# A change to a kernel

A Trainium2 kernel in Tile. Each change is traced through the code before it is run; then its result is given, and at the end why.

## The inputs

From the reference program:

~~~python
kernel_name = 'mk_adj_preln_d2_adj_1024_4aee23'
def setup_inputs(seed: int = 0):
    np.random.seed(seed)
    _w = jnp.asarray
    def _rec_inputs():
        import jax
        import jax.numpy as jnp
        _gk = jax.random.key(seed)
        x = -0.0003929 + 0.9999 * jax.random.normal(jax.random.fold_in(_gk, 1), (32, 512, 1024), jnp.float32)
        _a = jax.random.bernoulli(jax.random.fold_in(_gk, 2), 0.015625, (512, 512))
        _a = jnp.logical_or(_a, jnp.swapaxes(_a, -1, -2))
        _a = jnp.logical_or(_a, jnp.eye(512, dtype=bool))
        _af = _a.astype(jnp.float32)
        _af = _af * jax.random.uniform(jax.random.fold_in(_gk, 3), (512, 512), jnp.float32, 0.05, 0.198159)
        adj = _af
        return x, adj
    x, adj = _rec_inputs()
    def _L0_gnn_setup():
        import jax, jax.numpy as jnp
        import numpy as np
        NEG_SLOPE = 0.01
        key = jax.random.key(seed)
        k1, k2, k3, k4, k5 = jax.random.split(key, 5)
        B, C, N, O = (32, 512, 1024, 512)
        x = jax.random.normal(k1, (B, C, N), dtype=jnp.float32)
        wq = jax.random.normal(k2, (C,), dtype=jnp.float32) * (1.0 / np.sqrt(C))
        wk = jax.random.normal(k3, (C,), dtype=jnp.float32) * (1.0 / np.sqrt(C))
        wm = jax.random.normal(k4, (O, C), dtype=jnp.float32) * (1.0 / np.sqrt(C))
        bm = jax.random.normal(k5, (O,), dtype=jnp.float32) * 0.01
        return {'x': x, 'wq': wq, 'wk': wk, 'wm': wm, 'bm': bm}
    _L0_gnn_all = _L0_gnn_setup()
    _L0_gnn_in = {k: v for k, v in _L0_gnn_all.items() if k in ('wq', 'wk', 'bm', )}
    del _L0_gnn_all
    def _L1_gnn_setup():
        import jax, jax.numpy as jnp
        import numpy as np
        DIM = 199
        K_HOP = 3
        def _khop_support(n, k):
            A = np.eye(n, dtype=np.float64)
            idx = np.arange(n)
            A[idx, (idx + 1) % n] = 1.0
            A[(idx + 1) % n, idx] = 1.0
            S = np.linalg.matrix_power(A, k)
            return (S > 0).astype(np.float32)
        key = jax.random.key(seed)
        kx, kk = jax.random.split(key)
        batch, n, f = (256, DIM, 1024)
        x = jax.random.normal(kx, (batch, n, f), dtype=jnp.float32)
        support = jnp.asarray(_khop_support(n, K_HOP))
        limit = float(np.sqrt(6.0 / (n + n)))
        kernel = jax.random.uniform(kk, (n, n), minval=-limit, maxval=limit, dtype=jnp.float32)
        bias = jnp.zeros((f,), dtype=jnp.float32)
        return {'x': x, 'support': support, 'kernel': kernel, 'bias': bias}
    _L1_gnn_all = _L1_gnn_setup()
    _L1_gnn_in = {k: v for k, v in _L1_gnn_all.items() if k in ('bias', )}
    del _L1_gnn_all
    return {
        "x": x,
        "adj": adj,
        "L0_gnn_wq": _L0_gnn_in["wq"],
        "L0_gnn_wk": _L0_gnn_in["wk"],
        "L0_gnn_bm": _L0_gnn_in["bm"],
        "L1_gnn_bias": _L1_gnn_in["bias"],
    }
~~~

## The kernel

This version passes the check below.

~~~python
from contextlib import ExitStack
import concourse.bass as bass
import concourse.tile as tile
from concourse import mybir
from concourse.bass import ts
from concourse.masks import make_identity, make_lower_triangular, make_upper_triangular
from concourse._compat import with_exitstack
F32 = mybir.dt.float32
BF16 = mybir.dt.bfloat16
U32 = mybir.dt.uint32
AF = mybir.ActivationFunctionType
ALU = mybir.AluOpType
AX = mybir.AxisListType
P = 128
HALF = 512
SLOPE = 0.01
EPS = 1e-5
DATA = 126
PAIRS = 63
QUAD = 32
ROUND = 12582912.0
FAR = -1.0e30
ORDER = (4, 3, 5, 2, 6, 1, 7, 0, 8)
DONE = mybir.DependencyInfo(mybir.DependencyClass.Sync, mybir.DependencyReason.DATA)
@with_exitstack
def kernel_body(
    ctx: ExitStack,
    tc: tile.TileContext,
    x: bass.AP,
    adj: bass.AP,
    wq: bass.AP,
    wk: bass.AP,
    bm: bass.AP,
    bias: bass.AP,
    out: bass.AP,
):
    nc = tc.nc
    B, C, N = x.shape
    NC = C // P
    NN = N // P
    NH = N // HALF
    NB = N // DATA + 1
    NQ = N * QUAD // P
    W = C + 1
    HP = P // 2
    const = ctx.enter_context(tc.tile_pool(name="const", bufs=1))
    xp = ctx.enter_context(tc.tile_pool(name="xp", bufs=7))
    yp = ctx.enter_context(tc.tile_pool(name="yp", bufs=7))
    hp = ctx.enter_context(tc.tile_pool(name="hp", bufs=NC))
    vp = ctx.enter_context(tc.tile_pool(name="vp", bufs=6))
    vsp = ctx.enter_context(tc.tile_pool(name="vsp", bufs=5))
    tp = ctx.enter_context(tc.tile_pool(name="tp", bufs=3))
    gp = ctx.enter_context(tc.tile_pool(name="gp", bufs=4))
    wp = ctx.enter_context(tc.tile_pool(name="wp", bufs=1))
    sp = ctx.enter_context(tc.tile_pool(name="sp", bufs=2))
    dr = ctx.enter_context(tc.tile_pool(name="dr", bufs=1, space=bass.MemoryType.DRAM))
    ps = ctx.enter_context(tc.tile_pool(name="ps", bufs=2, space=bass.MemoryType.PSUM))
    ps_s = ctx.enter_context(tc.tile_pool(name="ps_s", bufs=1, space=bass.MemoryType.PSUM))
    adjn = gp.tile([P, NC, C], F32, tag="G", name="adjn")
    nc.sync.dma_start(adjn, adj.rearrange("(r p) c -> p r c", p=P))
    wqk = const.tile([P, NC, QUAD], F32, name="wqk")
    nc.vector.memset(wqk, 0.0)
    nc.scalar.dma_start(wqk[:, :, 0], wq.rearrange("(c p) -> p c", p=P))
    nc.scalar.dma_start(wqk[:, :, 1], wk.rearrange("(c p) -> p c", p=P))
    bm_sb = const.tile([P, NC], F32, name="bm_sb")
    nc.scalar.dma_start(bm_sb, bm.rearrange("(c p) -> p c", p=P))
    bias_sb = const.tile([P, N], F32, name="bias_sb")
    nc.scalar.dma_start(bias_sb, bias.partition_broadcast(P))
    ident = const.tile([P, P], F32, name="ident")
    make_identity(nc, ident)
    before = const.tile([P, P], F32, name="before")
    make_lower_triangular(nc, before, diag=False)
    low = const.tile([P, P], F32, name="low")
    make_lower_triangular(nc, low, diag=True)
    up = const.tile([P, P], F32, name="up")
    make_upper_triangular(nc, up, diag=False)
    mask_a = const.tile([P, HP], F32, name="mask_a")
    nc.vector.tensor_copy(mask_a[0:HP, :], before[0:HP, 0:HP])
    nc.vector.tensor_copy(mask_a[HP:P, :], low[HP:P, HP:P])
    mask_b = const.tile([P, HP], F32, name="mask_b")
    nc.vector.tensor_copy(mask_b[0:HP, :], up[0:HP, 0:HP])
    nc.vector.tensor_copy(mask_b[HP:P, :], up[HP:P, HP:P])
    nc.vector.memset(mask_b[:, 0:1], 1.0)
    ones = const.tile([P, P], F32, name="ones")
    nc.vector.memset(ones, 1.0)
    eps_sb = const.tile([P, 1], F32, name="eps_sb")
    nc.vector.memset(eps_sb, EPS)
    nbm = const.tile([P, NC], F32, name="nbm")
    nc.vector.tensor_scalar(nbm, bm_sb, -1.0, None, ALU.mult)
    vds = [dr.tile([NB * P, W], F32, name=f"vd_{i}") for i in range(2)]
    tds = [dr.tile([NB * HP, 3 * W], F32, name=f"td_{i}") for i in range(2)]
    qds = [dr.tile([P // QUAD, NQ], F32, name=f"qd_{i}") for i in range(2)]
    pad = vp.tile([P, W], F32, tag="v", name="pad")
    nc.vector.memset(pad, 0.0)
    nc.vector.memset(pad[:, C : C + 1], FAR)
    for i in range(2):
        for h in range(NB):
            nc.sync.dma_start(vds[i][ts(h, P), :], pad)
    wmT = const.tile([P, NC, C], F32, name="wmT")
    for c in range(NC):
        pt = ps.tile([P, HALF], F32, tag="mm", name=f"pt_{c}")
        for o in range(NC):
            nc.tensor.transpose(pt[:, ts(o, P)], adjn[:, o, ts(c, P)], ident)
        nc.vector.tensor_copy(wmT[:, c, :], pt)
    wsq = const.tile([P, NC, C], F32, name="wsq")
    nc.gpsimd.tensor_tensor(wsq, adjn, adjn, ALU.mult)
    steps = []
    def at(t, f, *args):
        steps.append((t, len(steps), f, args))
    class Batch:
        pass
    def load(s, c):
        t = xp.tile([P, N], F32, tag="x", name=f"x_{s.b}_{c}")
        nc.sync.dma_start(t, x[s.b, ts(c, P), :])
        s.x[c] = t
    def reload(s, c):
        t = yp.tile([P, N], F32, tag="y", name=f"y_{s.b}_{c}")
        nc.sync.dma_start(t, x[s.b, ts(c, P), :])
        s.x[c] = t
    def shift(s, c):
        nc.gpsimd.tensor_scalar(s.x[c], s.x[c], bm_sb[:, c : c + 1], 1.0, ALU.add, ALU.mult)
    def stats(s, layer, c):
        if c == 0:
            s.mv = sp.tile([P, NC, 2], F32, tag=f"mv{layer}", name=f"mv{layer}_{s.b}")
        st = sp.tile([P, NH, 6], F32, tag=f"st{layer}", name=f"st{layer}_{s.b}_{c}")
        for i in range(NH):
            nc.vector.bn_stats(st[:, i, :], s.x[c][:, ts(i, HALF)])
        nc.vector.bn_aggr(s.mv[:, c, :], st.rearrange("p i s -> p (i s)"))
    def norm(s, layer):
        std = sp.tile([P, NC], F32, tag=f"std{layer}", name=f"std{layer}_{s.b}")
        nc.scalar.activation(std, s.mv[:, :, 1], AF.Sqrt, bias=eps_sb)
        s.rstd = sp.tile([P, NC], F32, tag=f"rstd{layer}", name=f"rstd{layer}_{s.b}")
        nc.vector.reciprocal(s.rstd, std)
        s.nmr = sp.tile([P, NC], F32, tag=f"nmr{layer}", name=f"nmr{layer}_{s.b}")
        nc.vector.scalar_tensor_tensor(s.nmr, s.mv[:, :, 0], -1.0, s.rstd, ALU.mult, ALU.mult)
        s.h = []
    def relu(s, layer, c):
        h = s.x[c]
        if layer == 1:
            h = hp.tile([P, N], F32, tag="h", name=f"h_{s.b}_{c}")
        nc.scalar.activation(
            h, s.x[c], AF.Relu, bias=s.nmr[:, c : c + 1], scale=s.rstd[:, c : c + 1]
        )
        s.h.append(h)
        if layer == 1:
            nc.gpsimd.tensor_tensor(s.x[c], s.x[c], bias_sb, ALU.add)
    def scores(s):
        pq = ps_s.tile([P, NQ], F32, tag="small", name=f"pq_{s.b}")
        for c in range(NC):
            for g in range(P // QUAD):
                nc.tensor.matmul(
                    pq[ts(g, QUAD), :], wqk[:, c, :], s.h[c][:, ts(g, NQ)],
                    start=(c == 0), stop=(c == NC - 1),
                )
        s.qr = sp.tile([P, NQ], F32, tag="qr", name=f"qr_{s.b}", bufs=1)
        nc.vector.tensor_copy(s.qr, pq)
        qd = qds[s.b % 2]
        nc.sync.dma_start(qd, s.qr[0:P:QUAD, :])
        s.qrow = wp.tile([P, N], F32, tag="qrow", name=f"qrow_{s.b}")
        nc.sync.dma_start(s.qrow, qd.rearrange("g n -> (g n)").partition_broadcast(P))
    def columns(s):
        pr = ps_s.tile([P, NQ // P, P], F32, tag="small", name=f"pr_{s.b}")
        for i in range(NQ // P):
            nc.tensor.transpose(pr[:, i, :], s.qr[:, ts(i, P)], ident)
        s.qk = sp.tile([P, 2, NN], F32, tag="qk", name=f"qk_{s.b}")
        for t in range(2):
            nc.vector.tensor_copy(
                s.qk[:, t, :].rearrange("p (g i) -> p g i", i=NQ // P),
                pr.rearrange("p i (g r) -> p g i r", r=QUAD)[:, :, :, t],
            )
    def factors(s):
        qmax = sp.tile([P, 1], F32, tag="qmax", name=f"qmax_{s.b}")
        nc.vector.tensor_reduce(qmax, s.qrow, AX.X, ALU.max)
        s.nq = sp.tile([P, 2], F32, tag="nq", name=f"nq_{s.b}")
        nc.vector.tensor_scalar(s.nq[:, 0:1], qmax, -1.0, None, ALU.mult)
        nc.vector.tensor_scalar(s.nq[:, 1:2], qmax, -SLOPE, None, ALU.mult)
        s.top = sp.tile([P, NN], F32, tag="top", name=f"top_{s.b}")
        nc.vector.tensor_scalar(s.top, s.qk[:, 1, :], qmax, 0.0, ALU.add, ALU.max)
        s.B = sp.tile([P, NN], F32, tag="B", name=f"B_{s.b}", bufs=4)
        nc.scalar.activation(s.B, s.top, AF.Exp, scale=SLOPE - 1.0)
        s.cnt = sp.tile([P, 3, NN], F32, tag="cnt", name=f"cnt_{s.b}")
        s.sgn = sp.tile([P, NN], F32, tag="sgn", name=f"sgn_{s.b}")
    def rank(s, j):
        qc = s.qk[:, 0, j : j + 1]
        junk = wp.tile([P, N], BF16, tag="junk", name=f"junk_{s.b}_{j}")
        first = 0.0
        if j:
            nc.vector.tensor_scalar(
                junk[:, 0 : j * P], s.qrow[:, 0 : j * P], qc, None, ALU.is_le, ALU.add,
                accum_out=s.cnt[:, 0, j : j + 1],
            )
            first = s.cnt[:, 0, j : j + 1]
        nc.vector.tensor_scalar(
            junk[:, j * P :], s.qrow[:, j * P :], qc, first, ALU.is_lt, ALU.add,
            accum_out=s.cnt[:, 1, j : j + 1],
        )
        nc.vector.scalar_tensor_tensor(
            junk[:, ts(j, P)], s.qrow[:, ts(j, P)], qc, before, ALU.is_equal, ALU.mult,
            accum_out=s.cnt[:, 2, j : j + 1],
        )
    def lower(s, j):
        junk = wp.tile([P, N], BF16, tag="junk2", name=f"junk2_{s.b}_{j}")
        nc.scalar.activation(
            junk, s.qrow, AF.Sign, bias=s.qk[:, 1, j : j + 1], accum_out=s.sgn[:, j : j + 1]
        )
    def pairs(rk, name, s):
        n = rk.shape[1]
        pair = sp.tile([P, n], F32, tag=f"pair{name}", name=f"pair{name}_{s.b}")
        nc.vector.tensor_scalar(pair, rk, 0.5, -0.25, ALU.mult, ALU.add)
        nc.vector.tensor_scalar(pair, pair, ROUND, -ROUND, ALU.add, ALU.add)
        block = sp.tile([P, n], F32, tag=f"block{name}", name=f"block{name}_{s.b}")
        nc.vector.tensor_scalar(
            block, pair, 1.0 / PAIRS, 0.5 / PAIRS - 0.5, ALU.mult, ALU.add
        )
        nc.vector.tensor_scalar(block, block, ROUND, -ROUND, ALU.add, ALU.add)
        return pair, block
    def to_rows(s, i):
        n = NN // 2
        j = slice(i * n, i * n + n)
        rk = sp.tile([P, n], F32, tag="rk", name=f"rk_{s.b}_{i}")
        nc.vector.tensor_tensor(rk, s.cnt[:, 1, j], s.cnt[:, 2, j], ALU.add)
        pair, block = pairs(rk, "q", s)
        nc.vector.tensor_scalar(rk, rk, float(HP), 1.0, ALU.mult, ALU.add)
        nc.vector.scalar_tensor_tensor(rk, pair, 1.0 - P, rk, ALU.mult, ALU.add)
        s.idx[i] = sp.tile([P, n], U32, tag="idx", name=f"idx_{s.b}_{i}", bufs=4)
        nc.vector.scalar_tensor_tensor(s.idx[i], block, HP + 1.0, rk, ALU.mult, ALU.add)
    def from_rows(s):
        rk = sp.tile([P, NN], F32, tag="rk2", name=f"rk2_{s.b}")
        nc.vector.tensor_scalar(rk, s.sgn, -0.5, N / 2.0, ALU.mult, ALU.add)
        nc.vector.tensor_scalar(rk, rk, ROUND, -ROUND, ALU.add, ALU.add)
        pair, block = pairs(rk, "r", s)
        s.idg = sp.tile([P, NN], U32, tag="idg", name=f"idg_{s.b}", bufs=3)
        nc.vector.scalar_tensor_tensor(s.idg, pair, 1.0, block, ALU.add, ALU.add)
        nc.vector.scalar_tensor_tensor(rk, pair, -2.0, rk, ALU.mult, ALU.add)
        s.arg = sp.tile([P, 2, NN], F32, tag="arg", name=f"arg_{s.b}", bufs=3)
        nc.vector.tensor_scalar(s.arg[:, 0, :], rk, SLOPE - 1.0, 1.0, ALU.mult, ALU.add)
        nc.vector.tensor_tensor(rk, rk, s.top, ALU.mult)
        nc.vector.tensor_scalar(rk, rk, SLOPE - 1.0, None, ALU.mult)
        nc.vector.scalar_tensor_tensor(
            s.arg[:, 1, :], s.arg[:, 0, :], s.nq[:, 0:1], rk, ALU.mult, ALU.add
        )
    def value(s, j):
        pv = ps.tile([P, HALF], F32, tag="mm", name=f"pv_{s.b}_{j}")
        for c in range(NC):
            nc.tensor.matmul(
                pv, s.h[c][:, ts(j, P)], wmT[:, c, :], start=(c == 0), stop=(c == NC - 1)
            )
        s.pv[j] = pv
    def spread(s, j):
        v = vp.tile([P, W], F32, tag="v", name=f"v_{s.b}_{j}")
        nc.scalar.copy(v[:, 0:C], s.pv.pop(j))
        s.v[j] = v
    def scatter(s, j):
        v = s.v.pop(j)
        nc.gpsimd.tensor_copy(v[:, C:W], s.qk[:, 0, j : j + 1])
        i = nc.gpsimd.indirect_dma_start(
            vds[s.b % 2][:, :],
            bass.IndirectOffsetOnAxis(ap=s.idx[j // 4][:, j % 4 : j % 4 + 1], axis=0),
            v[:, :], None,
        )
        for k in s.sc:
            tc.declare_no_dep(
                i.ins, k, query=mybir.DependencyQuery.ANY_SYNC, reason="ranks differ, so rows do"
            )
        s.sc.append(i.ins)
    def fetch(s):
        for i in range(0, NB, 3):
            t = vsp.tile([P, 3, W], F32, tag="vs", name=f"vs_{s.b}_{i}")
            for n in range(3):
                h = ORDER[i + n]
                s.vs[h] = t[:, n, :]
                d = nc.sync.dma_start(t[:, n, :], vds[s.b % 2][ts(h, P), :])
                for k in s.sc:
                    tc.add_manual_dep(d.ins, k.name, DONE, reason="any of them may hold a row")
    def keep(s):
        td = tds[s.b % 2]
        for h in range(NB):
            nc.sync.dma_start(td[ts(h, HP), 2 * W :], s.vs[h][0:HP, :])
    def weights(s):
        q = sp.tile([P, 2, NB], F32, tag="q", name=f"q_{s.b}")
        for h in range(NB):
            nc.vector.tensor_copy(q[:, 0, h : h + 1], s.vs[h][:, C:W])
            nc.vector.tensor_copy(q[:, 1, NB - 1 - h : NB - h], s.vs[h][:, C:W])
        s.w = sp.tile([P, 2, NB], F32, tag="w", name=f"w_{s.b}")
        nc.scalar.activation(s.w[:, 0, :], q[:, 0, :], AF.Exp, bias=s.nq[:, 0:1])
        nc.scalar.activation(
            s.w[:, 1, :], q[:, 1, :], AF.Exp, bias=s.nq[:, 1:2], scale=SLOPE
        )
        e = sp.tile([P, 2, NB], F32, tag="e", name=f"e_{s.b}")
        nc.vector.memset(e, 0.0)
        for h in range(NB - 2, -1, -1):
            nc.vector.tensor_tensor(
                e[:, :, h : h + 1], e[:, :, h + 1 : h + 2], s.w[:, :, h + 1 : h + 2], ALU.add
            )
        pd = ps_s.tile([P, NB], F32, tag="small", name=f"pd_{s.b}")
        for k, mask in enumerate((mask_a, mask_b)):
            nc.tensor.matmul(pd[ts(k, HP), :], mask, s.w[:, k, :], start=True, stop=False)
            nc.tensor.matmul(
                pd[ts(k, HP), :], ones[:, 0:HP], e[:, k, :], start=False, stop=True
            )
        s.den = sp.tile([P, NB], F32, tag="den", name=f"den_{s.b}")
        nc.vector.tensor_copy(s.den, pd)
    def stationary(s, i):
        s.sm[i] = []
        for k, (mask, row) in enumerate(((mask_a, 0), (mask_b, HP))):
            m = sp.tile([P, HP], F32, tag="sm", name=f"sm_{s.b}_{i}_{k}", bufs=6)
            nc.vector.tensor_scalar(
                m, mask, s.w[:, k, NB - 1 - i : NB - i], ident[:, row : row + 1],
                ALU.mult, ALU.add,
            )
            s.sm[i].append(m)
    def scan(s, i):
        p = ps.tile([P, C], F32, tag="sc", name=f"sc_{s.b}_{i}", bufs=3)
        for k, h in enumerate((NB - 1 - i, i)):
            nc.tensor.matmul(
                p[ts(k, HP), :], s.sm[i][k], s.vs[h][:, 0:C], start=True, stop=True
            )
        s.sm.pop(i)
        s.pt[i] = p
    def sums(s, i):
        p = s.pt.pop(i)
        ha, hb = NB - 1 - i, i
        if i < NB - 1:
            nc.scalar.copy(s.vs[ha - 1][0:1, 0:C], p[0:1, :])
            nc.scalar.copy(s.vs[hb + 1][HP : HP + 1, 0:C], p[HP : HP + 1, :])
        t = tp.tile([P, W], F32, tag="t", name=f"t_{s.b}_{i}")
        nc.scalar.copy(t[:, 0:C], p)
        nc.vector.tensor_copy(t[:, C:W], s.den[:, ha : ha + 1])
        td = tds[s.b % 2]
        nc.sync.dma_start(td[ts(ha, HP), 0:W], t[0:HP, :])
        nc.sync.dma_start(td[ts(hb, HP), W : 2 * W], t[HP:P, :])
    def gather(s, j):
        if j % 2 == 0:
            s.g[j // 2] = gp.tile([P, 2, 3 * W], F32, tag="G", name=f"g_{s.b}_{j // 2}")
        nc.gpsimd.indirect_dma_start(
            s.g[j // 2][:, j % 2, :], None,
            tds[s.b % 2][:, :], bass.IndirectOffsetOnAxis(ap=s.idg[:, j : j + 1], axis=0),
        )
    def share(s, i):
        g = s.g[i]
        js = slice(2 * i, 2 * i + 2)
        cf = sp.tile([P, 3, 2], F32, tag="cf", name=f"cf_{s.b}_{i}")
        c = cf[:, 2, :]
        nc.vector.tensor_tensor(c, g[:, :, 3 * W - 1], s.arg[:, 0, js], ALU.mult)
        nc.vector.tensor_tensor(c, c, s.arg[:, 1, js], ALU.add)
        nc.scalar.activation(c, c, AF.Exp)
        den = sp.tile([P, 2], F32, tag="dn", name=f"dn_{s.b}_{i}")
        nc.vector.tensor_tensor(den, g[:, :, 2 * W - 1], s.B[:, js], ALU.mult)
        nc.vector.tensor_tensor(den, den, g[:, :, W - 1], ALU.add)
        nc.vector.tensor_tensor(den, den, c, ALU.add)
        nc.vector.reciprocal(cf[:, 0, :], den)
        nc.vector.tensor_tensor(cf[:, 1, :], cf[:, 0, :], s.B[:, js], ALU.mult)
        nc.vector.tensor_tensor(c, c, cf[:, 0, :], ALU.mult)
        for n in range(2):
            r = g[:, n, 0:C]
            nc.scalar.mul(r, r, cf[:, 0, n : n + 1])
            for k in (1, 2):
                nc.vector.scalar_tensor_tensor(
                    r, g[:, n, k * W : k * W + C], cf[:, k, n : n + 1], r, ALU.mult, ALU.add
                )
            s.r[2 * i + n] = r
    def turn(s, i, o):
        pt = ps.tile([P, HALF], F32, tag="tr", name=f"tr_{s.b}_{i}_{o}")
        for j in range(4):
            nc.tensor.transpose(pt[:, ts(j, P)], s.r[4 * i + j][:, ts(o, P)], ident)
        xh = s.x[o][:, ts(i, HALF)]
        nc.vector.scalar_tensor_tensor(xh, pt, nbm[:, o : o + 1], xh, ALU.max, ALU.add)
    def propagate(s, c, i):
        pg = ps.tile([P, HALF], F32, tag="mm", name=f"pg_{s.b}_{c}_{i}")
        for r in range(NC):
            nc.tensor.matmul(
                pg, wsq[:, r, ts(c, P)], s.h[r][:, ts(i, HALF)],
                start=(r == 0), stop=(r == NC - 1),
            )
        s.pg[c, i] = pg
    def finish(s, c, i):
        xh = s.x[c][:, ts(i, HALF)]
        nc.vector.tensor_tensor(xh, xh, s.pg.pop((c, i)), ALU.add)
        if i == NH - 1:
            nc.sync.dma_start(out[s.b, ts(c, P), :], s.x[c])
    T = 80.0
    for b in range(B):
        s = Batch()
        s.b, s.pv, s.v, s.sm, s.pt, s.g, s.r, s.pg = b, {}, {}, {}, {}, {}, {}, {}
        s.x, s.vs, s.idx, s.sc = {}, {}, {}, []
        t0 = b * T
        for c in range(NC):
            at(t0 + (0, 1, 2, 13)[c], load, s, c)
            at(t0 + 12 + 3.5 * c, stats, s, 0, c)
            at(t0 + 30 + 2.6 * c, relu, s, 0, c)
        at(t0 + 28, norm, s, 0)
        at(t0 + 42, scores, s)
        at(t0 + 45, columns, s)
        at(t0 + 60, factors, s)
        for j in range(NN):
            at(t0 + 61 + 4 * j, rank, s, j)
            at(t0 + 61 + 4 * j, lower, s, j)
            at(t0 + 54 + 4.4 * j, value, s, j)
            at(t0 + 58.5 + 4.4 * j, spread, s, j)
            at(t0 + (80 if j < 4 else 92) + 1.6 * j, scatter, s, j)
        at(t0 + 77.5, to_rows, s, 0)
        at(t0 + 93.5, to_rows, s, 1)
        at(t0 + 95, from_rows, s)
        at(t0 + 144, fetch, s)
        at(t0 + 174, weights, s)
        at(t0 + 174, keep, s)
        for i in range(NB):
            at(t0 + 176 + 8 * i, stationary, s, i)
            at(t0 + 180 + 8 * i, scan, s, i)
            at(t0 + 182 + 8 * i, sums, s, i)
        for j in range(NN):
            at(t0 + 254 + 1.6 * j, gather, s, j)
        for c in range(NC):
            at(t0 + 250 + 5 * c, reload, s, c)
            at(t0 + 269 + 3 * c, shift, s, c)
        for i in range(4):
            at(t0 + 277 + 5 * i, share, s, i)
        for i in range(2):
            for o in range(NC):
                at(t0 + 286 + 10 * i + 1.5 * o, turn, s, i, o)
        for c in range(NC):
            at(t0 + 299 + 2.5 * c, stats, s, 1, c)
            at(t0 + 312 + 2.6 * c, relu, s, 1, c)
        at(t0 + 310, norm, s, 1)
        for c in range(NC):
            for i in range(NH):
                u = 2 * c + i
                at(t0 + 324 + 4.4 * u, propagate, s, c, i)
                at(t0 + 328 + 4.4 * u, finish, s, c, i)
    steps.sort(key=lambda e: e[:2])
    with tc.manual_schedule():
        for _, _, f, args in steps:
            f(*args)
_INS = ["x", "adj", "L0_gnn_wq", "L0_gnn_wk", "L0_gnn_bm", "L1_gnn_bias"]
def kernel(**inputs):
    import numpy as _np
    import concourse.bacc as _bacc
    import concourse.tile as _tile
    from concourse import mybir as _mybir
    from concourse.bass_utils import run_bass_kernel_spmd as _run
    nc = _bacc.Bacc("TRN2", target_bir_lowering=False, num_devices=1)
    arrays, args = {}, []
    for name in _INS:
        a = _np.ascontiguousarray(inputs[name])
        arrays[f"in_{name}_dram"] = a
        args.append(
            nc.dram_tensor(f"in_{name}_dram", a.shape, _mybir.dt.from_np(a.dtype), kind="ExternalInput").ap()
        )
    shape = inputs["x"].shape
    args.append(nc.dram_tensor("out_0_dram", shape, _mybir.dt.float32, kind="ExternalOutput").ap())
    with _tile.TileContext(nc) as tc:
        kernel_body(tc, *args)
    r = _run(nc, [arrays], core_ids=[0])
    return r.results[0]["out_0_dram"]
~~~

## The check

Each version is built for the chip and then run in the instruction-level simulator with its race detector on. The run must end, and the outputs must be finite and agree with the reference within bounds. A version can fail by a data race, a semaphore race, a deadlock, NaN or inf, wrong values, a read of memory that it has not written, or a refusal by the build. The simulator fills memory that was never written with NaN and refuses most reads of bytes that still belong to an earlier tile. Tile gives a tile its slot at its first write; tiles of one tag take their slots in the order in which the code first writes them, while other ready work may be reordered; a deadlock over slots is found when the kernel is built.

## Change 1, to the kernel above

~~~diff
--- before.py
+++ after.py
@@ -45,12 +45,12 @@
     HP = P // 2
     const = ctx.enter_context(tc.tile_pool(name="const", bufs=1))
     xp = ctx.enter_context(tc.tile_pool(name="xp", bufs=7))
-    yp = ctx.enter_context(tc.tile_pool(name="yp", bufs=7))
+    yp = ctx.enter_context(tc.tile_pool(name="yp", bufs=8))
     hp = ctx.enter_context(tc.tile_pool(name="hp", bufs=NC))
     vp = ctx.enter_context(tc.tile_pool(name="vp", bufs=6))
     vsp = ctx.enter_context(tc.tile_pool(name="vsp", bufs=5))
     tp = ctx.enter_context(tc.tile_pool(name="tp", bufs=3))
-    gp = ctx.enter_context(tc.tile_pool(name="gp", bufs=4))
+    gp = ctx.enter_context(tc.tile_pool(name="gp", bufs=1))
     wp = ctx.enter_context(tc.tile_pool(name="wp", bufs=1))
     sp = ctx.enter_context(tc.tile_pool(name="sp", bufs=2))
     dr = ctx.enter_context(tc.tile_pool(name="dr", bufs=1, space=bass.MemoryType.DRAM))
@@ -70,9 +70,9 @@
     make_identity(nc, ident)
     before = const.tile([P, P], F32, name="before")
     make_lower_triangular(nc, before, diag=False)
-    low = const.tile([P, P], F32, name="low")
+    low = vp.tile([P, P], F32, tag="v", name="low")
     make_lower_triangular(nc, low, diag=True)
-    up = const.tile([P, P], F32, name="up")
+    up = vp.tile([P, P], F32, tag="v", name="up")
     make_upper_triangular(nc, up, diag=False)
     mask_a = const.tile([P, HP], F32, name="mask_a")
     nc.vector.tensor_copy(mask_a[0:HP, :], before[0:HP, 0:HP])
@@ -81,7 +81,7 @@
     nc.vector.tensor_copy(mask_b[0:HP, :], up[0:HP, 0:HP])
     nc.vector.tensor_copy(mask_b[HP:P, :], up[HP:P, HP:P])
     nc.vector.memset(mask_b[:, 0:1], 1.0)
-    ones = const.tile([P, P], F32, name="ones")
+    ones = const.tile([P, HP], F32, name="ones")
     nc.vector.memset(ones, 1.0)
     eps_sb = const.tile([P, 1], F32, name="eps_sb")
     nc.vector.memset(eps_sb, EPS)
@@ -127,10 +127,11 @@
             nc.vector.bn_stats(st[:, i, :], s.x[c][:, ts(i, HALF)])
         nc.vector.bn_aggr(s.mv[:, c, :], st.rearrange("p i s -> p (i s)"))
     def norm(s, layer):
-        std = sp.tile([P, NC], F32, tag=f"std{layer}", name=f"std{layer}_{s.b}")
-        nc.scalar.activation(std, s.mv[:, :, 1], AF.Sqrt, bias=eps_sb)
+        s.std = sp.tile([P, NC], F32, tag=f"std{layer}", name=f"std{layer}_{s.b}")
+        nc.scalar.activation(s.std, s.mv[:, :, 1], AF.Sqrt, bias=eps_sb)
+    def slopes(s, layer):
         s.rstd = sp.tile([P, NC], F32, tag=f"rstd{layer}", name=f"rstd{layer}_{s.b}")
-        nc.vector.reciprocal(s.rstd, std)
+        nc.vector.reciprocal(s.rstd, s.std)
         s.nmr = sp.tile([P, NC], F32, tag=f"nmr{layer}", name=f"nmr{layer}_{s.b}")
         nc.vector.scalar_tensor_tensor(s.nmr, s.mv[:, :, 0], -1.0, s.rstd, ALU.mult, ALU.mult)
         s.h = []
@@ -152,7 +153,7 @@
                     pq[ts(g, QUAD), :], wqk[:, c, :], s.h[c][:, ts(g, NQ)],
                     start=(c == 0), stop=(c == NC - 1),
                 )
-        s.qr = sp.tile([P, NQ], F32, tag="qr", name=f"qr_{s.b}", bufs=1)
+        s.qr = wp.tile([P, NQ], F32, tag="junk", name=f"qr_{s.b}")
         nc.vector.tensor_copy(s.qr, pq)
         qd = qds[s.b % 2]
         nc.sync.dma_start(qd, s.qr[0:P:QUAD, :])
@@ -296,17 +297,17 @@
         for k, mask in enumerate((mask_a, mask_b)):
             nc.tensor.matmul(pd[ts(k, HP), :], mask, s.w[:, k, :], start=True, stop=False)
             nc.tensor.matmul(
-                pd[ts(k, HP), :], ones[:, 0:HP], e[:, k, :], start=False, stop=True
+                pd[ts(k, HP), :], ones, e[:, k, :], start=False, stop=True
             )
         s.den = sp.tile([P, NB], F32, tag="den", name=f"den_{s.b}")
         nc.vector.tensor_copy(s.den, pd)
     def stationary(s, i):
         s.sm[i] = []
         for k, (mask, row) in enumerate(((mask_a, 0), (mask_b, HP))):
-            m = sp.tile([P, HP], F32, tag="sm", name=f"sm_{s.b}_{i}_{k}", bufs=6)
-            nc.vector.tensor_scalar(
-                m, mask, s.w[:, k, NB - 1 - i : NB - i], ident[:, row : row + 1],
-                ALU.mult, ALU.add,
+            m = sp.tile([P, HP], F32, tag="sm", name=f"sm_{s.b}_{i}_{k}", bufs=4)
+            nc.scalar.activation(
+                m, mask, AF.Identity, bias=ident[:, row : row + 1],
+                scale=s.w[:, k, NB - 1 - i : NB - i],
             )
             s.sm[i].append(m)
     def scan(s, i):
@@ -330,39 +331,38 @@
         nc.sync.dma_start(td[ts(ha, HP), 0:W], t[0:HP, :])
         nc.sync.dma_start(td[ts(hb, HP), W : 2 * W], t[HP:P, :])
     def gather(s, j):
-        if j % 2 == 0:
-            s.g[j // 2] = gp.tile([P, 2, 3 * W], F32, tag="G", name=f"g_{s.b}_{j // 2}")
+        if j == 0:
+            s.g = gp.tile([P, NN, 3 * W], F32, tag="G", name=f"g_{s.b}")
         nc.gpsimd.indirect_dma_start(
-            s.g[j // 2][:, j % 2, :], None,
+            s.g[:, j, :], None,
             tds[s.b % 2][:, :], bass.IndirectOffsetOnAxis(ap=s.idg[:, j : j + 1], axis=0),
         )
-    def share(s, i):
-        g = s.g[i]
-        js = slice(2 * i, 2 * i + 2)
-        cf = sp.tile([P, 3, 2], F32, tag="cf", name=f"cf_{s.b}_{i}")
-        c = cf[:, 2, :]
-        nc.vector.tensor_tensor(c, g[:, :, 3 * W - 1], s.arg[:, 0, js], ALU.mult)
-        nc.vector.tensor_tensor(c, c, s.arg[:, 1, js], ALU.add)
+    def excess(s):
+        s.cf = sp.tile([P, 3, NN], F32, tag="cf", name=f"cf_{s.b}")
+        c = s.cf[:, 2, :]
+        nc.vector.tensor_tensor(c, s.g[:, :, 3 * W - 1], s.arg[:, 0, :], ALU.mult)
+        nc.vector.tensor_tensor(c, c, s.arg[:, 1, :], ALU.add)
         nc.scalar.activation(c, c, AF.Exp)
-        den = sp.tile([P, 2], F32, tag="dn", name=f"dn_{s.b}_{i}")
-        nc.vector.tensor_tensor(den, g[:, :, 2 * W - 1], s.B[:, js], ALU.mult)
+    def divide(s):
+        g, cf = s.g, s.cf
+        den = sp.tile([P, NN], F32, tag="dn", name=f"dn_{s.b}")
+        nc.vector.tensor_tensor(den, g[:, :, 2 * W - 1], s.B, ALU.mult)
         nc.vector.tensor_tensor(den, den, g[:, :, W - 1], ALU.add)
-        nc.vector.tensor_tensor(den, den, c, ALU.add)
+        nc.vector.tensor_tensor(den, den, cf[:, 2, :], ALU.add)
         nc.vector.reciprocal(cf[:, 0, :], den)
-        nc.vector.tensor_tensor(cf[:, 1, :], cf[:, 0, :], s.B[:, js], ALU.mult)
-        nc.vector.tensor_tensor(c, c, cf[:, 0, :], ALU.mult)
-        for n in range(2):
-            r = g[:, n, 0:C]
-            nc.scalar.mul(r, r, cf[:, 0, n : n + 1])
-            for k in (1, 2):
-                nc.vector.scalar_tensor_tensor(
-                    r, g[:, n, k * W : k * W + C], cf[:, k, n : n + 1], r, ALU.mult, ALU.add
-                )
-            s.r[2 * i + n] = r
+        nc.vector.tensor_tensor(cf[:, 1, :], cf[:, 0, :], s.B, ALU.mult)
+        nc.vector.tensor_tensor(cf[:, 2, :], cf[:, 0, :], cf[:, 2, :], ALU.mult)
+    def combine(s, j):
+        r = s.g[:, j, 0:C]
+        nc.scalar.mul(r, r, s.cf[:, 0, j : j + 1])
+        for k in (1, 2):
+            nc.vector.scalar_tensor_tensor(
+                r, s.g[:, j, k * W : k * W + C], s.cf[:, k, j : j + 1], r, ALU.mult, ALU.add
+            )
     def turn(s, i, o):
         pt = ps.tile([P, HALF], F32, tag="tr", name=f"tr_{s.b}_{i}_{o}")
         for j in range(4):
-            nc.tensor.transpose(pt[:, ts(j, P)], s.r[4 * i + j][:, ts(o, P)], ident)
+            nc.tensor.transpose(pt[:, ts(j, P)], s.g[:, 4 * i + j, ts(o, P)], ident)
         xh = s.x[o][:, ts(i, HALF)]
         nc.vector.scalar_tensor_tensor(xh, pt, nbm[:, o : o + 1], xh, ALU.max, ALU.add)
     def propagate(s, c, i):
@@ -381,52 +381,56 @@
     T = 80.0
     for b in range(B):
         s = Batch()
-        s.b, s.pv, s.v, s.sm, s.pt, s.g, s.r, s.pg = b, {}, {}, {}, {}, {}, {}, {}
+        s.b, s.pv, s.v, s.sm, s.pt, s.pg = b, {}, {}, {}, {}, {}
         s.x, s.vs, s.idx, s.sc = {}, {}, {}, []
         t0 = b * T
         for c in range(NC):
-            at(t0 + (0, 1, 2, 13)[c], load, s, c)
-            at(t0 + 12 + 3.5 * c, stats, s, 0, c)
-            at(t0 + 30 + 2.6 * c, relu, s, 0, c)
-        at(t0 + 28, norm, s, 0)
-        at(t0 + 42, scores, s)
-        at(t0 + 45, columns, s)
-        at(t0 + 60, factors, s)
+            at(t0 + (-4, -3, -2, 12)[c], load, s, c)
+            at(t0 + (10, 13, 16, 24)[c], stats, s, 0, c)
+            at(t0 + 34 + 2.6 * c, relu, s, 0, c)
+        at(t0 + 29, norm, s, 0)
+        at(t0 + 33, slopes, s, 0)
+        at(t0 + 46, scores, s)
+        at(t0 + 49, columns, s)
+        at(t0 + 64, factors, s)
         for j in range(NN):
-            at(t0 + 61 + 4 * j, rank, s, j)
-            at(t0 + 61 + 4 * j, lower, s, j)
+            at(t0 + 65 + 3.5 * j, rank, s, j)
+            at(t0 + 65 + 3.5 * j, lower, s, j)
             at(t0 + 54 + 4.4 * j, value, s, j)
             at(t0 + 58.5 + 4.4 * j, spread, s, j)
-            at(t0 + (80 if j < 4 else 92) + 1.6 * j, scatter, s, j)
-        at(t0 + 77.5, to_rows, s, 0)
+            at(t0 + (82 if j < 4 else 92) + 1.6 * j, scatter, s, j)
+        at(t0 + 79.5, to_rows, s, 0)
         at(t0 + 93.5, to_rows, s, 1)
         at(t0 + 95, from_rows, s)
-        at(t0 + 144, fetch, s)
-        at(t0 + 174, weights, s)
-        at(t0 + 174, keep, s)
+        at(t0 + 120, fetch, s)
+        at(t0 + 158, weights, s)
+        at(t0 + 158, keep, s)
         for i in range(NB):
-            at(t0 + 176 + 8 * i, stationary, s, i)
-            at(t0 + 180 + 8 * i, scan, s, i)
-            at(t0 + 182 + 8 * i, sums, s, i)
+            at(t0 + 162 + 8 * i, stationary, s, i)
+            at(t0 + 168 + 8 * i, scan, s, i)
+            at(t0 + 170 + 8 * i, sums, s, i)
         for j in range(NN):
-            at(t0 + 254 + 1.6 * j, gather, s, j)
-        for c in range(NC):
-            at(t0 + 250 + 5 * c, reload, s, c)
-            at(t0 + 269 + 3 * c, shift, s, c)
-        for i in range(4):
-            at(t0 + 277 + 5 * i, share, s, i)
+            at(t0 + 242 + 1.6 * j, gather, s, j)
+        for c in range(NC):
+            at(t0 + 230 + 3 * c, reload, s, c)
+            at(t0 + 256 + 2 * c, shift, s, c)
+        at(t0 + 280, excess, s)
+        at(t0 + 283, divide, s)
+        for j in range(NN):
+            at(t0 + 284 + 2.5 * j, combine, s, j)
         for i in range(2):
             for o in range(NC):
-                at(t0 + 286 + 10 * i + 1.5 * o, turn, s, i, o)
-        for c in range(NC):
-            at(t0 + 299 + 2.5 * c, stats, s, 1, c)
-            at(t0 + 312 + 2.6 * c, relu, s, 1, c)
-        at(t0 + 310, norm, s, 1)
+                at(t0 + 295 + 10 * i + 1.5 * o, turn, s, i, o)
+        for c in range(NC):
+            at(t0 + 307 + 2.5 * c, stats, s, 1, c)
+            at(t0 + 322 + 2.6 * c, relu, s, 1, c)
+        at(t0 + 317, norm, s, 1)
+        at(t0 + 321, slopes, s, 1)
         for c in range(NC):
             for i in range(NH):
                 u = 2 * c + i
-                at(t0 + 324 + 4.4 * u, propagate, s, c, i)
-                at(t0 + 328 + 4.4 * u, finish, s, c, i)
+                at(t0 + 333 + 4.4 * u, propagate, s, c, i)
+                at(t0 + 337.5 + 4.4 * u, finish, s, c, i)
     steps.sort(key=lambda e: e[:2])
     with tc.manual_schedule():
         for _, _, f, args in steps:
~~~

### Trace

1. The hunks in order:
 - `yp` goes 7→8 and `gp` 4→1.
 - `low` and `up` move from `const` to `vp` tag "v".
 - `ones` becomes [P, 64].
 - `norm` is split into `norm` and `slopes`, passing `s.std`.
 - `qr` moves to `wp` tag "junk", which has one slot.
 - The denominator matmul takes `ones` whole.
 - "sm" goes 6→4 and is written by a ScalarE activation.
 - `gather` fills one tile [P, 8, 1539]. `share` becomes `excess`, `divide` and `combine`, and `turn` reads `s.g`.
 - The dictionaries `s.g` and `s.r` go, and nearly every step time moves.

2. Space, in bytes per partition, each tile rounded up to 32.
 - const: 512+32+4096+512+512+256·3+32+32+8192·2 = 22880.
 - xp 28672, yp 32768, hp 16384, vp 6·2080 = 12480, vsp 5·6176 = 30880, tp 6240.
 - gp 8·1539·4 = 49248, wp 4096+2048+2048 = 8192.
 - sp: "sm" 4·256 = 1024, "cf" 192, "dn" 64, and about 2976 for the rest, 4256 in all.
 - The sum is 212000. The Trainium skill's SBUF page gives 224 KiB less 16 KiB scratch, about 208 KiB = 212992. It fits with about 1 KB left, unless the builder reserves more than that.

3. Setup tiles in "v". First writes run `low`, `up`, `pad`, then the v tiles, with six slots. Both masks are copied out of `low` and `up` before the batches begin, and no later line reads them. `ones` is used only with 64 columns. Closed.

4. `x` tiles, 7 slots. Layer 0 keeps x as h until `value` 7 at local time 84.8. The next batch loads at 76, 77, 78 and 92. The first three make 4+3 = 7 live, and the fourth comes after 84.8. For `y`, reloads of the next batch stand at 310 to 319 while the old four live until 368.3: 8 live in 8 slots. The following batch asks at 390. Closed.

5. `norm` and `slopes`. `stats` 0 ends at 24, `norm` is at 29, `slopes` 33, relu 34. In layer 1 the last `stats` is at 314.5, then 317, 321 and 322. `s.std`, `s.mv` and `s.h` are set before each read. Layer 0's `s.h` was last read at 84.8, before the reset at 321. Closed.

6. `qr` in the "junk" slot. It is written at 46 and read by the store to `qd` and by the transposes at 49. `junk_0` first writes at 65. Its `rank` reads `qrow`, which comes from `qd`, so the store feeds it. The last `junk` is at 89.5 and the next `qr` at 126. Program order holds no inversion, and the tracked release orders VectorE's write after the DMA and TensorE reads.

7. Ranks to scatter. `rank` 3 is at 75.5, `to_rows` 0 at 79.5, scatters at 82 to 86.8. `rank` 7 is at 89.5, `to_rows` 1 at 93.5, `from_rows` 95, scatters 98.4 to 103.2. v_6 at 84.9 takes the slot of v_0, scattered at 82; v_7 at 89.3 takes that of v_1, scattered at 83.6. `fetch` at 120 finds all eight entries in `s.sc`. `vds` is reused by scatter of b+2 at 242, and `tds` by `keep` at 318 against gathers ending at 253.2. Closed.

8. `vs` tiles, 5 slots, 3 per batch. Is the third tile of b+1 asked for too early? Its `fetch` is at 200. Two tiles take the free slots. The third needs the tile with h = 4, 3, 5, whose last access is `scan` i = 5 (h = 3 and 5) at 168+40 = 208. So the request precedes the release in program order. Before the change the times were 224 and 220, which left no inversion.

9. Does step 8 form a cycle? `scan` 5 needs:
 - `sm` from ScalarE at 202, in slots freed by `scan` 3.
 - a "sc" bank freed by `sums` 2.
 - `sums` 4's copies on ScalarE. Its `t` tile reuses the slot of t_1, stored at 178, ahead of the fetch on SP's queue.

 Ahead of it on TensorE stands `scores` of b+2 at 206, whose x tiles were loaded by 172. `propagate` of b-2 at 203.8 needs only `finish` at 199.5. On ScalarE stand relu of b+2, and `excess` and `combine` of b-1, whose gathers come from stores ending at 154. None needs an SP DMA issued after the blocked fetch. Even with SP stalled, `scan` 5 runs and frees the slot.

10. Can the builder accept such an inversion? The old times contain one: `value` 7 at local 84.8 asks for an "mm" bank while pv_6 (spread at 84.9) and another batch's pg_0 (84 to 88) hold both. That version builds, and ready work on other engines can go ahead of a write that waits for a slot. This supports acceptance without proving it for SP's queue.

11. PSUM. "mm": `value` at 54+4.4j and `spread` at 58.5+4.4j leave two live. Propagates, modulo 80, run 13 to 43.8 with finishes to 48.3, between 9.3 and 54. "small" holds pq, pr and pd at 46, 49 and 78 modulo 80, each read out in its own step. Banks are 2+2+3+1 = 8. Closed.

12. `stationary`. The old form is mask·w + ident column. The activation computes func(scale·in + bias) with [P, 1] pointers for both, which the ScalarE page permits, and identity is a filler function in every table set. The values are the same. `stationary` i+1 at 170+8i follows `scan` i at 168+8i, so two of four slots are live.

13. The `g` tile. Gathers 242 to 253.2 follow the last `sums` at 234. `excess` at 280, `divide` 283 and `combine` 284 to 301.5 keep the former arithmetic over eight columns. `turn` 0 at 295 needs combines through 291.5; `turn` 1 at 305 needs them through 301.5. The next batch first writes the slot at 322, after the last `turn` at 309.5. `cf[:, 2, :]` is read into `den` before it is scaled, as before.

14. Longer-lived small tiles. B (4 slots) is written at 64 and read at 283, with reuse at 384. `arg` (3) is written at 95, read at 280, reused at 335. `idg` is read by 253.2 and reused at 335. `den` and `w` (2) are read by 234 and reused at 318. `nq` is read at 158 and reused at 224. All hold.

15. Weighing: no read lacks its writer and no formula changes. The riskiest new access is the third `vs` tile's first write at 200, which waits on `scan` 5 at 208; step 9 finds that nothing `scan` 5 needs lies behind it. The remaining risks are a stricter builder order there, and the thin space margin of step 2. A pass is expected.

Verdict before the run: it passes the check (chance of passing: 82 in 100).

### Result

The version passed the check.

## Why change 1 passed

A near version deadlocked:

~~~text
DeadlockException: Deadlock detected!
Tile y_1_3_1654 (needed by I-1655, InstDMACopy from kernel.py::118) is waiting for a slot of tag 'y' of pool 'yp' (bufs=7); all of that tag's slots are held by y_0_0_987, y_0_1_1005, y_0_2_1018, y_0_3_1081, y_1_0_1550, y_1_1_1572, y_1_2_1589.
Tile pg_0_2_0_1905 (needed by I-1906, InstMatmult from kernel.py::371) is waiting for a slot of tag 'mm' of pool 'ps' (bufs=2); all of that tag's slots are held by pg_0_1_0_1867, pg_0_1_1_1897.
If the tiles on a line above must be live at the same time, raise bufs= for their tag or give some of them another tag.
  line 455, in kernel: with _tile.TileContext(nc) as tc:
~~~

From that version to this one (the hunks that bear on the fault; 5 others are left out):

~~~diff
--- before.py
+++ after.py
@@ -46,5 +46,5 @@
     const = ctx.enter_context(tc.tile_pool(name="const", bufs=1))
     xp = ctx.enter_context(tc.tile_pool(name="xp", bufs=7))
-    yp = ctx.enter_context(tc.tile_pool(name="yp", bufs=7))
+    yp = ctx.enter_context(tc.tile_pool(name="yp", bufs=8))
     hp = ctx.enter_context(tc.tile_pool(name="hp", bufs=NC))
     vp = ctx.enter_context(tc.tile_pool(name="vp", bufs=6))
~~~

The easiest place to break is the reload on SP's queue. `at(t0 + 230 + 3 * c, reload, s, c)` puts batch 1's four reloads at 310 to 319. Batch 0's first tile is stored only at 341.9, in `finish`. So 4+4 = 8 y tiles are live, and `bufs=8` holds them.

The near version has the same step times and seven slots. Its message names y_1_3 waiting while four y_0 and three y_1 tiles hold all seven. The store that frees y_0_0 is a later DMA on the same SP queue, behind the blocked reload. That closes the cycle.

The `mm` line is likely a consequence. `load` of batch 4's fourth tile (332) sits behind the reload, so `stats` at 344 stops VectorE before the `finish` at 346.3. pg_0_1_0 and pg_0_1_1 then stay live.

The kernel before the change managed with seven: its fourth reload stood at 345, after the first store at 332.4.

The other shown edits save 1024+256+1024+512 = 2816 bytes. Without them the eighth slot would bring 214816 bytes, above the 212992 that the SBUF page gives; that refusal is not run.

The deciding rule, that in a manually scheduled kernel a write waits for a slot whose release must not lie behind it in a queue, comes from the message and the code's order.

On a chip. No chip run of this version is shown, and a pass in the simulator leaves that open.

The trace in hindsight. Step 4 decided it: eight live y tiles in eight slots. It omitted that the releasing store shares SP's queue with the reload, which makes seven slots a deadlock rather than a delay.

Its words "the old four live until 368.3" are false. The stores stand at 341.9, 350.7, 359.5 and 368.3, so all four are live only until 341.9. The closure survives, since 319 comes earlier.

Step 2 recounts to 212000 bytes, about 800 under the limit. The pass settles that doubt, and steps 8 to 10's: the third `vs` tile asked for at 200, before `scan` 5 at 208, builds. Step 10 leaned on a guess about the builder. Step 15 ranked `vs` as riskiest; the near run shows that y was the place one slot decided.

To carry over. When step times move in a manually scheduled kernel, count the live tiles of each tag at every first write. Where slots fall short, check whether the releasing access is queued behind the waiting one on the same engine, as the output store is behind the reload here.
